# A change to a kernel

A Trainium2 kernel in raw Bass. Each change is traced through the code before it is run; then its result is given, and at the end why.

## The inputs

The reference program's inputs, by name, type and shape:

~~~text
x: float32 [50000, 256]
src: int32 [25000]
dst: int32 [25000]
edge_weight: float32 [25000]
L0_gnn_W1: float32 [256, 256]
L0_gnn_a_src1: float32 [4, 64]
L0_gnn_a_dst1: float32 [4, 64]
L0_gnn_b1: float32 [256]
L0_gnn_W2: float32 [256, 256]
L0_gnn_a_src2: float32 [4, 64]
L0_gnn_a_dst2: float32 [4, 64]
L0_gnn_b2: float32 [256]
L1_gnn_Wq: float32 [256, 256]
L1_gnn_Wk: float32 [256, 256]
L1_gnn_Wv: float32 [256, 256]
L2_gnn_W: float32 [256, 256]
L2_gnn_b: float32 [256]
L2_gnn_mag_w: float32 [1, 256]
L2_gnn_mag_b: float32 [1]
L2_gnn_attn_w: float32 [1, 512]
L3_gnn_W6: float32 [256, 256]
L3_gnn_b6: float32 [256]
L3_gnn_W7: float32 [256, 256]
L3_gnn_b7: float32 [256]
L3_gnn_Wp: float32 [256, 256]
L3_gnn_bp: float32 [256]
~~~

## The kernel

This version passes the check below. Parts that the changes do not touch are left out, as marked.

~~~python
import concourse.bass as bass
from concourse import mybir
from contextlib import ExitStack
F32 = mybir.dt.float32
I32 = mybir.dt.int32
BF16 = mybir.dt.bfloat16
ALU = mybir.AluOpType
ACT = mybir.ActivationFunctionType
AX = mybir.AxisListType
P = 128
D = 256
KB = D // P
UNROLL = 2
G = 4
CH = 7
GS = 7
SLOTS = 3
PIECES = (slice(0, 4), slice(4, 7))
HOTS = 5
F1W = 264
# ... lines 21 to 27 stand in the diff
    if type(sem) is Running:
        sem, base = sem.sem, sem.base
    if type(value) is int:
        if value > 0:
            eng.wait_ge(sem, base + value)
    else:
        eng.wait_ge(sem, value + base)
        eng.sem_inc(passed, 1)
class Running:
    def __init__(self, sem):
        self.sem, self.base = sem, 0
class At:
# ... lines 40 to 47 left out
    def slot4(self):
# ... lines 49 to 54 left out
    @property
    def use(self):
        return self.turn * (self.unroll // 2) + self.s // 2
    def alive(self, count):
        return type(self.n) is not int or 0 <= self.n < count
def pipeline(eng, count, depth, body, unroll=UNROLL):
    for n in range(count + depth):
        body(At(n, n // unroll, n % unroll, unroll))
def unrolled(eng, count, depth, body):
    for n in range(count + depth):
        body(At(n, n // UNROLL, n % UNROLL))
# ... lines 66 to 75 stand in the diff
        return self.n
    def need(self, n):
        self.eng.wait_ge(self.sem, n)
    def __call__(self, ins):
        self.need(self.go(ins))
def take(steps, count=None):
    while count is None or count > 0:
        if next(steps, "end") == "end":
# ... lines 84 to 106 stand in the diff
def magnitude(nc, link, fac, e, r, un, unc, n2):
    V = nc.vector
    n = link.go(V.tensor_scalar(fac, e, 1.0, None, ALU.add))
    yield
    if un is not None:
        V.tensor_tensor(un, n2, r, ALU.mult)
    link.need(n)
    n = link.go(V.reciprocal(fac, fac))
    yield
    link.need(n)
    n = link.go(V.scalar_tensor_tensor(fac, fac, 1.5 / ROOT, r, ALU.mult, ALU.mult))
    yield
    link.need(n)
    if un is not None:
        n = link.go(V.tensor_tensor(un, un, fac, ALU.mult))
        yield
        link.need(n)
        n = link.go(V.tensor_scalar(unc, un, 1.0 / ROOT, 1e-15, ALU.mult, ALU.max))
        yield
        link.need(n)
def expmap_scale(nc, link, scale, th, unc, a, b):
    V = nc.vector
    V.reciprocal(a, unc)
    n = link.go(V.tensor_scalar(b, th, 1e-8, None, ALU.add))
    yield
    for op in (lambda: V.reciprocal(b, b),
               lambda: V.tensor_tensor(scale, th, a, ALU.mult),
               lambda: V.tensor_scalar(b, b, 0.95, 1.0, ALU.mult, ALU.min),
               lambda: V.tensor_tensor(scale, scale, b, ALU.mult)):
        link.need(n)
        n = link.go(op())
        yield
    link.need(n)
# ... lines 140 to 147 stand in the diff
    yield
    link.need(n)
    n = link.go(V.tensor_tensor(var, dm, var, ALU.add))
    yield
    link.need(n)
def gnn_program(nc, x, src, dst, edge_weight, W1, a_src1, a_dst1, b1, W2, a_src2, a_dst2, b2,
                Wq, Wk, Wv, WL, bL, mag_w, mag_b, attn_w, W6, b6, W7, b7, Wp, bp, out):
    N, E = x.shape[0], src.shape[0]
    NC = -(-E // (P * CH))
    T = NC * CH
    EP = T * P
# ... lines 159 to 163 left out
    U = -(-N // (G * P))
# ... lines 165 to 180 left out
    PLACE = nc.dram_tensor("PLACE", (N, PW), I32, kind="Internal").ap()
# ... lines 182 to 186 left out
    with ctx:
        def sb(name, shape, dt=F32, on=ctx):
            return on.enter_context(nc.sbuf_tensor(name, shape, dt))
# ... lines 190 to 194 left out
        index = sb("index", [P, T, 10], I32)
# ... lines 196 to 221 left out
        place_ix = sb("place_ix", [P, T, 2], I32, on=place_stack)
        place = sb("place", [P, T, 2], I32, on=place_stack)
# ... lines 224 to 231 left out
        class Phase:
            count = 0
            def __enter__(self):
                Phase.count += 1
                self.tag = f"_{Phase.count}"
                self.st = ExitStack()
                self.st.__enter__()
# ... lines 239 to 241 left out
            def sem(self, name):
                s = self.st.enter_context(nc.semaphore(name + self.tag))
# ... lines 244 to 247 left out
            def sb(self, name, shape, dt=F32):
                return sb(name + self.tag, shape, dt, self.st)
            def ps(self, name, shape, dt=F32):
                return self.st.enter_context(nc.psum_tensor(name + self.tag, shape, dt))
            def __exit__(self, *err):
                if err[0] is None:
                    with nc.Block() as block:
                        @block.gpsimd
                        def _(pool):
                            for s in self.sems:
                                pool.sem_clear(s)
                return self.st.__exit__(*err)
        with Phase() as ph:
# ... lines 261 to 263 left out
            own_row = ph.sb("own_row", [NP_, NJ, PW], I32)
            ids, bits = ph.sb("ids", [P, T], I32), ph.sb("bits", [P, T], I32)
            s_row, place_out, t7_out = ph.sem("s_row"), ph.sem("place_out"), ph.sem("t7_out")
            raw = [ph.sb(f"raw{k}", [P, NB, P], I32) for k in range(3)]
# ... lines 268 to 285 left out
            with nc.Block() as block:
                def load_rows(eng, to, flat, n):
                    full, count = n // P, 0
                    for b in range(NB):
                        r = min(full - b * P, P)
                        if r > 0:
                            eng.dma_start(to[0:r, b, :], flat[b * P * P:b * P * P + r * P]
                                          .rearrange("(t p) -> t p", p=P)).then_inc(s_ids, 16)
                            count += 1
                    if n % P:
                        q = full % P
                        eng.dma_start(to[q:q + 1, full // P, 0:n % P],
# ... lines 298 to 409 left out
                def _(dve):
# ... lines 411 to 450 left out
                    for row, parts, w in ((rb2, b2_parts, D), (rbl, bl_parts, F2W), (rb6, b6_parts, D)):
                        link(V.memset(parts[:, :], 0.0))
                        link(V.tensor_copy(left[:, 0:w], row[:, 0:w]))
                        for k in range(3):
                            at_ = slice(32 * k, 32 * k + 1)
                            link(V.tensor_copy(part[:, 0:w], left[:, 0:w]))
                            link(V.tensor_tensor(left[:, 0:w], left[:, 0:w], part[:, 0:w], ALU.subtract))
# ... lines 458 to 481 left out
                    link(V.tensor_scalar(ids[:, :], index[:, :, 0], 2, 127, ALU.logical_shift_right, ALU.bitwise_and))
                    link(V.tensor_copy(lo_f[:, :], ids[:, :]))
                    link(V.tensor_scalar(ids[:, :], index[:, :, 0], 9, 2, ALU.logical_shift_right,
# ... lines 485 to 489 left out
        with Phase() as ph:
            xin = ph.sb("xin", [P, 4, G, D])
            x1 = ph.sb("x1", [P, 4, G, D])
# ... lines 493 to 504 left out
            st = ph.sb("st", [P, 2 * G, 6])
            mean, dm = ph.sb("mean", [P, 2 * G]), ph.sb("dm", [P, 2 * G])
            var, ra = ph.sb("var", [P, 3 * G]), ph.sb("ra", [P, 3 * G])
            rt, nm = ph.sb("rt", [P, 2, 3 * G]), ph.sb("nm", [P, 2, 2 * G])
            n2, em, th = ph.sb("n2", [P, 2, G]), ph.sb("em", [P, 2, G]), ph.sb("th", [P, G])
            fac, un, unc = ph.sb("fac", [P, 2, G]), ph.sb("un", [P, G]), ph.sb("unc", [P, G])
            ga, gb, gc = ph.sb("ga", [P, G]), ph.sb("gb", [P, G]), ph.sb("gc", [P, G])
# ... lines 512 to 516 left out
            low_i, low_f = ph.sb("low_i", [P, 1], I32), ph.sb("low_f", [P, 1])
            edge_row = ph.sb("edge_row", [P, 2, GS, PW], I32)
# ... lines 519 to 523 left out
            s = {k: ph.sem(k) for k in (
                "ch", "stats", "h1_h", "h2", "zm", "exp", "g", "tp_h", "t_h", "mma_h", "mmb_h", "mmc_h",
                "f1_h", "f2_h", "hr_h", "em", "sq", "x1", "unc", "tanh", "x3", "ho", "oo", "warm", "pad", "low", "edge")}
            def rows_of(table, at):
                if type(at.n) is not int:
# ... lines 529 to 540 left out
            def turns_before(at, stage):
                if type(at.n) is not int:
# ... lines 543 to 553 left out
            with nc.Block() as block:
                @block.sync
                def _(sp):
                    ps = ph.passed["sp"]
                    def load(j):
                        hold(sp, s["h1_h"], j.n * 2 - 6, ps)
                        hold(sp, s["x1"], j.n - 3, ps)
                        view, np_ = rows_of(x, j)
                        sp.dma_start(xin[0:np_, j.slot4, :, :].rearrange("p r w -> p (r w)"), view)\
                            .then_inc(x_in[j.slot4], 16)
                    def unit(at):
                        if type(at.n) is int and at.n == 0:
# ... lines 566 to 661 left out
                def _(pe):
# ... lines 663 to 671 left out
                    def multiply_half(at, stage, q, turns, lhs, w, sem, bias=None):
# ... lines 673 to 675 left out
                        for r in range(2):
                            for k in range(KB):
                                last = nc.tensor.matmul(mm[PAIR[stage, q]][:, r, 0:F2W], lhs[:, q, 2 * r + k, :],
                                                        w[:, k, :], start=(k == 0), stop=(k == KB - 1))
                                if bias is not None and k == 0:
# ... lines 681 to 708 left out
                def _(act):
# ... lines 710 to 718 left out
                    def unit(at):
# ... lines 720 to 723 left out
                        if a.alive(U):
                            hold(act, s["stats"], at.n + 1, pa)
                            hold(act, s["tp_h"], turns_before(at.back(1), "c"), pa)
                            for r in range(G):
                                relu = nc.scalar.activation(h1[:, r, :], xin[:, a.slot4, r, :], ACT.Relu,
                                                            bias=nm[:, last_turn, r:r + 1],
                                                            scale=rt[:, last_turn, r:r + 1])
# ... lines 731 to 739 left out
                        if z.alive(U):
                            hold(act, s["f1_h"], z.n * 2 + 2, pa)
                            hold(act, s["g"], z.n, pa)
                            nc.scalar.activation(zm[:, :, :], f1o[:, z.slot, :, 0:D], ACT.Relu, scale=-1.0)\
# ... lines 744 to 749 left out
                        if z.alive(U):
                            hold(act, s["zm"], z.n + 1, pa)
                            nc.scalar.activation(zm[:, :, :], zm[:, :, :], ACT.Exp, scale=-1.0).then_inc(s["exp"], 1)
                        if c.alive(U):
                            hold(act, s["stats"], at.n + 1, pa)
                            hold(act, h2_out[c.slot], 16 * c.use, pa)
                            for r in range(G):
                                last = nc.scalar.activation(h2[:, c.slot, r, :], x1[:, c.slot4, r, :], ACT.Relu,
                                                            bias=nm[:, last_turn, G + r:G + r + 1],
                                                            scale=rt[:, last_turn, G + r:G + r + 1])
                            last.then_inc(s["h2"], 1)
                        if d.alive(U):
# ... lines 762 to 767 left out
                            nc.scalar.activation(em[:, d.slot, :], em[:, d.slot, :], ACT.Exp, scale=-1.0)\
# ... lines 769 to 771 left out
                        if e.alive(U):
                            hold(act, hl_out[e.slot], 16 * e.use, pa)
                            for r in range(G):
                                last = nc.scalar.activation(ho[:, e.slot, r, 0:258], hr[:, e.slot, r, 0:258], ACT.Copy,
                                                            scale=fac[:, e.slot, r:r + 1])
                            last.then_inc(s["ho"], 1)
                    pipeline(act, U, 5, unit, 4)
                @block.vector
                def _(dve):
                    pv = ph.passed["dve"]
                    V = nc.vector
                    link = Chain(dve, s["ch"])
                    link(V.memset(st[:, :, :], 1.0))
                    link(V.memset(var[:, :], 1.0))
# ... lines 786 to 798 stand in the diff
                        yield from rsqrt(nc, link, rt[:, at.slot, :], var[:, :], ra[:, :], ROOT)
                    def shifts(at):
                        if at.back(-1).alive(U) or at.back(2).alive(U):
                            V.scalar_tensor_tensor(nm[:, at.slot, :], mean[:, :], -0.5, rt[:, at.slot, 0:2 * G],
                                                   ALU.mult, ALU.mult).then_inc(s["stats"], 1)
                    def norms(at):
                        d = at.back(4)
                        hold(dve, s["ho"], d.n - 1, pv)
                        hold(dve, s["tanh"], d.n, pv)
                        yield from magnitude(nc, link, fac[:, d.slot, :], em[:, d.slot, :], rt[:, at.slot, 2 * G:3 * G],
                                             un[:, :], unc[:, :], n2[:, d.slot, :])
                    def scales(e):
                        hold(dve, s["tanh"], e.n + 1, pv)
                        yield from expmap_scale(nc, link, ga[:, :], th[:, :], unc[:, :], gb[:, :], gc[:, :])
                        n = link.go(V.tensor_tensor(ga[:, :], ga[:, :], fac[:, e.slot, :], ALU.mult))
# ... lines 814 to 820 stand in the diff
                        half = slice(2 * q, 2 * q + 2)
                        hold(dve, s[sem], at.n * 2 + (q + 1), pv)
                        V.tensor_tensor(out_rows[:, half, :], mm[PAIR[stage, q]][:, :, 0:F2W], wide(row, F2W, 2),
# ... lines 824 to 830 stand in the diff
                            V.tensor_tensor(oo[:, f.slot, :, :], x3o[:, f.slot, :, :], wide(gcn_const, D, G),
                                            ALU.add).then_inc(s["oo"], 1)
                        if at.back(-1).alive(U):
                            x_stats(at.back(-1))
                        if e.alive(U):
                            take(scales(e))
                            hold(dve, x3_out[e.slot], 16 * e.use, pv)
                            hold(dve, s["oo"], e.n - 1, pv)
                            for r in range(G):
                                last = V.scalar_tensor_tensor(x3o[:, e.slot, r, :], hr[:, e.slot, r, 0:D], ga[:, r:r + 1],
                                                              x1[:, e.slot4, r, :], ALU.mult, ALU.add)
# ... lines 842 to 848 left out
                            hold(dve, s["tp_h"], turns_before(at, "a"), pv)
                            V.scalar_tensor_tensor(g[:, :, :], zm[:, :, :], -1.0, f1o[:, z.slot, :, 0:D],
                                                   ALU.add, ALU.max).then_inc(s["g"], 1)
                        if b.alive(U):
                            hold(dve, f2_out[b.slot], 16 * b.use, pv)
                            for q in range(2):
                                evacuate(b, "b", "mmb_h", f2o[:, b.slot, :, :], rb2, "f2_h", q)
                            hold(dve, s["f2_h"], b.n * 2 + 2, pv)
                            hold(dve, s["h2"], b.n - 3, pv)
                            V.tensor_tensor(x1[:, b.slot4, :, :], xin[:, b.slot4, :, :], f2o[:, b.slot, :, 0:D],
# ... lines 859 to 867 stand in the diff
                            for q in range(2):
                                take(steps, 5)
                                evacuate(a, "a", "mma_h", f1o[:, a.slot, :, 0:F2W], rb1, "f1_h", q)
                        take(steps)
                        shifts(at)
                        if d.alive(U):
                            take(norms(at))
                            dve.sem_inc(s["unc"], 1)
                    pipeline(dve, U, 6, unit, 4)
                    dve.wait_ge(place_in, 32 * T)
# ... lines 878 to 885 left out
        class EdgePass(Phase):
# ... lines 887 to 918 left out
            def control(self, sp, at):
                ps = self.passed["sp"]
                if type(at.n) is int and at.n == 0:
# ... lines 922 to 938 left out
            def gathered(self, eng, at, k, passed):
                hold(eng, self.got_in[k][at.slot], 16 * G * (at.use + 1), passed)
# ... lines 941 to 957 left out
            def free_put(self, eng, at, passed):
                each = 16 * G if self.scatters else 16
                hold(eng, self.put_out[at.slot], each * at.use, passed)
# ... lines 961 to 974 left out
            def accumulate(self, pe, at, t):
# ... lines 976 to 983 left out
                if type(at.n) is int and tile == 0:
# ... lines 985 to 1011 left out
        class SoftPass(Phase):
# ... lines 1013 to 1015 left out
            def __enter__(self):
# ... lines 1017 to 1027 left out
                if self.dst is not None:
# ... lines 1029 to 1039 left out
                self.fetched = gathered_in if self.dst is not None else gathered_in[0:1]
                self.put_out, self.ctl_in = self.slots("put_out", 2), self.slots("ctl_in", 2)
                self.pen_in = self.slots("pen_in", 2)
                self.done = {k: self.sem(k) for k in ("start", "warm", "ch", "top", "turned", "most", "back", "diff", "wt",
# ... lines 1044 to 1048 left out
            def make_way(self, dve):
                if self.yields:
                    dve.drain()
# ... lines 1052 to 1103 left out
            def controlled(self, eng, n):
                hold(eng, self.ctl_in[n % 2], 32 * (n // 2 + 1), None)
            def gathered(self, eng, n):
                for group in self.fetched:
                    hold(eng, group[n % SLOTS], 16 * GS * (n // SLOTS + 1), None)
            def store(self, sp, n, table, rows, sem, count, stored):
                hold(sp, sem, count, None)
                sp.dma_start(edge_rows(table, n, GS), rows).then_inc(stored[n % 2], 16)
            def end_stores(self, sp, *stored):
                for group in (self.put_out, *stored):
                    for k in range(2):
                        sp.wait_ge(group[k], 16 * ((NS + 1 - k) // 2))
# ... lines 1116 to 1121 stand in the diff
                link(V.tensor_tensor(self.lg[:, :, 1, :], aim[:, :, 0:H], aim[:, :, H:2 * H], ALU.add))
                link(V.scalar_tensor_tensor(self.lg[:, :, :, :], self.lg[:, :, :, :], 0.2, self.lg[:, :, :, :],
                                            ALU.mult, ALU.max))
                hold(dve, self.done["turned"], n, None)
                V.tensor_tensor(self.top[:, :, :], self.lg[:, :, 0, :], self.lg[:, :, 1, :], ALU.max)\
                    .then_inc(self.done["top"], 1)
            def turn_scores(self, pe, n):
                hold(pe, self.done["top"], n + 1, None)
                hold(pe, self.done["most"], n, None)
                for t in range(GS):
                    last = nc.tensor.transpose(self.turned[0:self.h, t * P:(t + 1) * P], self.top[:, t, :], ident[:, :])
# ... lines 1133 to 1144 left out
            def turn_back(self, pe, n):
# ... lines 1146 to 1149 left out
                hold(pe, self.done["diff"], n, None)
# ... lines 1151 to 1156 left out
            def differences(self, dve, n):
# ... lines 1158 to 1160 left out
                V.tensor_tensor(self.weights(n), self.lg[:, :, :, :],
                                self.back[:, 0:GS, :].unsqueeze(2).to_broadcast([P, GS, K, H]), ALU.subtract)
                V.tensor_scalar(self.ratio(n), self.back[:, GS, :], 0.0, None, ALU.min).then_inc(self.done["diff"], 1)
            def exponents(self, act, n):
                hold(act, self.done["diff"], n + 1, None)
# ... lines 1166 to 1216 left out
            def free_put(self, eng, n):
                hold(eng, self.put_out[n % 2], 16 * (n // 2), None)
            def gat_output(self, dve, link, n, o, den, own=None):
# ... lines 1220 to 1222 left out
                nd = link.go(V.scalar_tensor_tensor(den, rows[:, :, D:D + H], 1e-16, self.w_own(n), ALU.add, ALU.add))
                if own is not None:
# ... lines 1225 to 1228 left out
                for k in PIECES:
                    last = V.tensor_tensor(o[:, k, :], o[:, k, :], rows[:, k, 0:D], ALU.add)
                    if k is PIECES[0]:
                        self.make_way(dve)
                no = link.go(last)
                link.need(nd)
                link(V.reciprocal(den, den))
                link.need(no)
                dve.sem_inc(self.done["used"], 1)
                for k in PIECES:
                    last = V.tensor_tensor(by_head(o[:, k, :], H), by_head(o[:, k, :], H),
                                           per_head(den[:, k, :], D // H), ALU.mult)
                    if k is PIECES[0]:
# ... lines 1242 to 1250 left out
        with SoftPass(HQ, 2, D + HQ, (F1, 0), (F1, 1), F2) as ph:
# ... lines 1252 to 1262 left out
            iota_i, iota_f = ph.sb("iota_i", [P, NCOL], I32), ph.sb("iota_f", [P, NCOL])
# ... lines 1264 to 1277 left out
            def incoming_totals(dve, link):
# ... lines 1279 to 1294 left out
                for k in range(2):
                    n = link.go(V.tensor_tensor_scan(total[:, k, :], before[:, k, :], wide_ps[0:TB, k * 256:k * 256 + P],
                                                     0.0, ALU.mult, ALU.add))
                link.need(n)
                V.tensor_copy(pair[:, 1, :], total[:, :, P - 1]).then_inc(d["sums"], 1)
                across("sums", "sums_turned", "tile_sums", "carry_turned", True)
                for k in range(2):
                    n = link.go(V.tensor_tensor_scan(total[:, k, :], before[:, k, :], wide_ps[0:TB, k * 256:k * 256 + P],
# ... lines 1303 to 1306 left out
                link.need(n)
                link(V.tensor_tensor(ends[:, :, :], ends[:, :, :], total[:, :, :], ALU.mult))
                for k in range(2):
                    n = link.go(V.tensor_tensor_scan(total[:, k, ::-1], after[:, k, ::-1], ends[:, k, ::-1], 0.0,
                                                     ALU.mult, ALU.add))
                link.need(n)
# ... lines 1313 to 1345 left out
            with nc.Block() as block:
# ... lines 1347 to 1377 left out
                def _(dve):
                    link = Chain(dve, d["ch"])
                    V = nc.vector
                    ph.start_dve(dve, link)
                    incoming_totals(dve, link)
                    dve.wait_ge(d["iota"], 1)
                    link(V.tensor_copy(iota_f[:, :], iota_i[:, :]))
                    def source_hots(n, tiles):
                        for t in tiles:
                            tile = n * GS + t
                            hold(dve, d["hot_used"], tile - HOTS + 1, None)
                            V.tensor_scalar(hot_lo[:, tile % HOTS, :], iota_f[:, 0:P], lo_f[:, tile:tile + 1],
                                            ew[:, tile:tile + 1], ALU.is_equal, ALU.mult)
# ... lines 1391 to 1397 stand in the diff
                        if within(b):
                            ph.carried(dve, b)
                            ph.gat_message(dve, b)
                            ph.select(dve, b).then_inc(d["msg"], 1)
                            ph.make_way(dve)
                        if within(c):
                            hold(dve, d["exp"], c + 1, None)
                            for k in PIECES:
                                last = V.scalar_tensor_tensor(o[:, c % SLOTS, k, :], zm[:, k, :], -1.0,
                                                              o[:, c % SLOTS, k, :], ALU.add, ALU.max)
                                if k is PIECES[0]:
# ... lines 1409 to 1411 left out
                        if within(b):
                            hold(dve, d["tp"], (b - 2) * GS, None)
                            for k in PIECES:
# ... lines 1415 to 1417 left out
                                if k is PIECES[0]:
# ... lines 1419 to 1468 left out
                def _(act):
                    ph.start_act(act)
                    def group(n):
# ... lines 1472 to 1474 left out
                        for t in range(GS + 2):
# ... lines 1476 to 1489 left out
                            if within(x) and t == 6:
                                hold(act, d["x"], x + 1, None)
                                hold(act, d["g"], x, None)
                                nc.scalar.activation(zm[:, :, :], o[:, x % SLOTS, :, :], ACT.Relu, scale=-1.0)\
                                    .then_inc(d["neg"], 1)
                                hold(act, d["neg"], x + 1, None)
                                nc.scalar.activation(zm[:, :, :], zm[:, :, :], ACT.Exp, scale=-1.0)\
                                    .then_inc(d["exp"], 1)
                    every(3, group)
        with SoftPass(HQ, 2, D + HQ, (F2, 7), (F2.rearrange("n (q w) -> (n q) w", w=8), 6), H2) as ph:
            ph.step("x1", "stats", "tp", "gt", "qm", "q")
            d = ph.done
            fe, xe = ph.sb("fe", [P, GS, D]), ph.sb("xe", [P, GS, D])
            x1 = ph.sb("x1", [P, 2, GS, D])
            den = ph.sb("den", [P, GS, HQ])
            st, mean, dm = ph.sb("st", [P, GS, 6]), ph.sb("mean", [P, GS]), ph.sb("dm", [P, GS])
            var, ra = ph.sb("var", [P, GS]), ph.sb("ra", [P, GS])
            rt, nm = ph.sb("rt", [P, 2, GS]), ph.sb("nm", [P, 2, GS])
# ... lines 1508 to 1512 left out
            with nc.Block() as block:
# ... lines 1514 to 1523 left out
                def _(sp):
                    def group(n):
# ... lines 1526 to 1532 left out
                        if within(j):
                            ph.store(sp, j, XE1, x1[:, j % 2, :, :], d["x1"], j + 1, x1_out)
                            ph.store(sp, j, H2, ph.put[:, j % 2, :, :], d["put"], j + 1, ph.put_out)
                        if within(n - 5):
                            ph.store(sp, n - 5, Q2, qo[:, (n - 5) % 2, :, :], d["q"], (n - 4) * GS, q_out)
                        if within(x):
                            hold(sp, d["x1"], x, None)
                            sp.dma_start(fe[:, :, :], edge_rows(F2, x, GS)[:, :, 0:D]).then_inc(fe_in, 16)
                            sp.dma_start(xe[:, :, :], edge_rows(XD, x, GS)).then_inc(fe_in, 16)
                    every(5, group)
                    ph.end_stores(sp, x1_out, q_out)
                @block.vector
                def _(dve):
                    link = Chain(dve, d["ch"])
# ... lines 1547 to 1553 stand in the diff
                        if within(b):
                            ph.carried(dve, b)
                            ph.gat_message(dve, b)
                            ph.select(dve, b).then_inc(d["msg"], 1)
                        if within(a):
                            ph.segment_most(dve, link, a)
                        if within(x):
                            s = x % 2
                            row = x1[:, s, :, :]
                            hold(dve, d["crow"], x + 1 if x == NS - 1 else x + 2, None)
                            hold(dve, fe_in, 32 * (x + 1), None)
# ... lines 1565 to 1569 left out
                        if within(x):
                            for k in PIECES:
                                last = V.tensor_tensor(row[:, k, :], row[:, k, :], xe[:, k, :], ALU.add)
                            last.then_inc(d["x1"], 1)
                            hold(dve, d["x1"], x + 1, None)
                            for t in range(GS):
                                last = V.bn_stats(st[:, t, :], x1[:, s, t, :])
                            link(last)
                            take(layernorm_stats(nc, link, st, mean[:, :], dm[:, :], var[:, :]))
                            take(rsqrt(nc, link, rt[:, s, :], var[:, :], ra[:, :], ROOT))
                            V.scalar_tensor_tensor(nm[:, s, :], mean[:, :], -0.5, rt[:, s, :],
                                                   ALU.mult, ALU.mult).then_inc(d["stats"], 1)
# ... lines 1582 to 1605 left out
                def _(act):
                    ph.start_act(act)
                    def group(n):
# ... lines 1609 to 1611 left out
                        if within(c):
                            s = c % 2
                            hold(act, d["stats"], c + 1, None)
                            ph.free_put(act, c)
                            hold(act, d["tp"], (c - 1) * GS, None)
                            for t in range(GS):
                                last = nc.scalar.activation(ph.put[:, s, t, :], x1[:, s, t, :], ACT.Relu,
                                                            bias=nm[:, s, t:t + 1], scale=rt[:, s, t:t + 1])
# ... lines 1620 to 1636 left out
        with EdgePass(D + NH, [(H2, 7), (Q2, 8)], HL) as ph:
            ph.step("tp", "ht", "kvm", "kv", "score", "exp", "x2", "stats", "h", "tp3", "h3", "mm", "raw",
# ... lines 1639 to 1654 left out
            st, mean, dm = ph.sb("st", [P, G, 6]), ph.sb("mean", [P, G]), ph.sb("dm", [P, G])
            var, ra = ph.sb("var", [P, 2 * G]), ph.sb("ra", [P, 2 * G])
            rt, nm = ph.sb("rt", [P, 2, 2 * G]), ph.sb("nm", [P, 2, G])
# ... lines 1658 to 1663 left out
            with nc.Block() as block:
# ... lines 1665 to 1724 left out
                            p, q = (e, t - 1) if t else (f, G - 1)
                            if p.alive(NG):
                                m = p.n * G + q
                                hold(pe, d["h3"], m + 1, pp)
                                hold(pe, d["raw"], m, pp)
                                product(mm[:, 0:F2W], h3[:, q % 2, :, :], wl).then_inc(d["mm"], 1)
                    pipeline(pe, NG, 5, group)
                @block.vector
                def _(dve):
                    link = Chain(dve, d["ch"])
                    pv = ph.passed["dve"]
# ... lines 1736 to 1742 stand in the diff
                            hold(dve, xe_in[v.slot], 16 * (v.use + 1), pv)
                            rows = ph.rows[:, v.slot, :, :]
                            nd = link.go(V.tensor_scalar(den[:, :, :], rows[:, :, D:D + NH], 1e-9, None, ALU.add))
                            link.need(nd)
                            link(V.reciprocal(den[:, :, :], den[:, :, :]))
                            link(V.tensor_tensor(heads(o[:, :, :], NH), heads(rows[:, :, 0:D], NH),
                                                 per_head(den[:, :, :], D // NH), ALU.mult))
                            dve.sem_inc(d["used"], 1)
                            hold(dve, x2_out[v.slot], 16 * v.use, pv)
                            hold(dve, d["h"], v.n - 1, pv)
                            V.tensor_tensor(x2[:, v.slot, :, :], o[:, :, :], xe[:, v.slot, :, :], ALU.add)\
# ... lines 1754 to 1756 left out
                            for t in range(G):
                                last = V.bn_stats(st[:, t, :], x2[:, v.slot, t, :])
                            n = link.go(last)
# ... lines 1760 to 1767 left out
                        if v.alive(NG):
                            link.need(n)
                            take(layernorm_stats(nc, link, st, mean[:, :], dm[:, :], var[:, 0:G]))
                        if y.alive(NG):
                            hold(dve, d["sq"], y.n + 1, pv)
                            link(V.tensor_scalar(var[:, G:2 * G], n2[:, y.slot, :], 1e-24, None, ALU.max))
                        if v.alive(NG) or y.alive(NG):
                            rsq = rt[:, v.slot, :]
                            take(rsqrt(nc, link, rsq, var[:, :], ra[:, :], ROOT))
                        if v.alive(NG):
                            V.scalar_tensor_tensor(nm[:, v.slot, :], mean[:, :], -0.5, rsq[:, 0:G],
                                                   ALU.mult, ALU.mult).then_inc(d["stats"], 1)
                        if f.alive(NG):
                            hold(dve, d["raw"], (f.n + 1) * G, pv)
                            hold(dve, d["sq"], f.n - 1, pv)
                            nh = link.go(V.tensor_tensor(hr[:, f.slot, :, :], raw[:, f.slot, :, :],
                                                         rbl[:, :].unsqueeze(1).to_broadcast([P, G, F2W]), ALU.add))
                        if y.alive(NG):
                            take(magnitude(nc, link, fac[:, :], em[:, y.slot, :], rsq[:, G:2 * G], None, None, None))
                        if f.alive(NG):
                            link.need(nh)
# ... lines 1789 to 1791 left out
                            ph.free_put(dve, y, pv)
                            for t in range(G):
                                last = V.tensor_scalar(ph.put[:, y.slot, t, 0:258], hr[:, y.slot, t, 0:258], fac[:, t:t + 1],
                                                       None, ALU.mult)
                            last.then_inc(d["put"], 1)
                            V.tensor_tensor(hl_score[:, bass.ds(y.n * G, G)], hr[:, y.slot, :, 257], fac[:, :], ALU.mult)
                        if b.alive(NG):
                            hold(dve, d["exp"], b.n + 1, pv)
                            hold(dve, d["acc"], b.n * G - G, pv)
                            V.tensor_tensor(heads(ph.msg[:, b.slot, :, 0:D], NH), heads(kvs[:, b.slot, :, D:2 * D], NH),
                                            per_head(sc[:, :, :], D // NH), ALU.mult)
# ... lines 1803 to 1809 stand in the diff
                    take(rsqrt(nc, link, rs[:, :], norm[:, :], rw[:, :]))
                    link(V.tensor_tensor(norm[:, :], rs[:, :], ew[:, :], ALU.mult))
                @block.scalar
                def _(act):
                    pa = ph.passed["act"]
                    ph.start_act(act)
                    def group(at):
                        b, c, v, e, f = (at.back(k) for k in range(1, 6))
                        if c.alive(NG):
                            hold(act, d["used"], c.n - 1, pa)
                        for t in range(G):
# ... lines 1821 to 1847 left out
                        if f.alive(NG):
                            hold(act, d["hr"], f.n + 1, pa)
                            hold(act, d["put"], f.n - 1, pa)
                            nc.scalar.activation(em[:, f.slot, :], em[:, f.slot, :], ACT.Exp, scale=-1.0)
# ... lines 1852 to 1855 left out
                        if v.alive(NG):
                            hold(act, d["stats"], v.n + 1, pa)
                            hold(act, d["tp3"], v.n * G - G, pa)
                            for r in range(G):
                                last = nc.scalar.activation(h[:, v.slot, r, :], x2[:, v.slot, r, :], ACT.Relu,
                                                            bias=nm[:, v.slot, r:r + 1], scale=rt[:, v.slot, r:r + 1])
                            last.then_inc(d["h"], 1)
                    pipeline(act, NG, 5, group)
        with SoftPass(1, 1, 259, (HL, 7), None, X3) as ph:
# ... lines 1865 to 1871 left out
            var, ra, rt = ph.sb("var", [P, GS]), ph.sb("ra", [P, GS]), ph.sb("rt", [P, GS])
            unc = ph.sb("unc", [P, GS])
            ga, gb, gc = ph.sb("ga", [P, GS]), ph.sb("gb", [P, GS]), ph.sb("gc", [P, GS])
# ... lines 1875 to 1889 left out
            def fill_scores(dve, link):
# ... lines 1891 to 1896 left out
                for k in range(2):
                    n = link.go(V.tensor_tensor_scan(fill[:, k, ::-1], keep[:, k, ::-1], kept[:, k, ::-1], 0.0,
# ... lines 1899 to 1901 left out
                link.need(n)
# ... lines 1903 to 1934 left out
            with nc.Block() as block:
# ... lines 1936 to 1959 left out
                            hold(sp, d["put"], c, None)
                            sp.dma_start(xe[:, :, :], edge_rows(XE2, c, GS)).then_inc(xe_in, 16)
                        if within(j):
                            ph.store(sp, j, X3, ph.put[:, j % 2, :, :], d["put"], j + 1, ph.put_out)
                    every(4, group)
                    ph.end_stores(sp)
                @block.vector
                def _(dve):
                    link = Chain(dve, d["ch"])
                    V = nc.vector
# ... lines 1970 to 1980 stand in the diff
                            V.tensor_scalar(ph.top[:, :, 0], ph.lg[:, :, 0, 0], -1e9, None, ALU.max)\
                                .then_inc(d["top"], 1)
                        if within(b):
                            hold(dve, d["wt"], b + 1, None)
                            hold(dve, d["rows"], b * GS, None)
                            hold(dve, d["acc"], (b - 1) * GS + 1, None)
                            V.tensor_scalar(ph.crow[:, :], ph.rows[:, 1 - b % 2, GS - 1, :], ph.ratio(b), None,
                                            ALU.mult).then_inc(d["crow"], 1)
                            ph.controlled(dve, b)
                            hold(dve, d["acc"], (b - 1) * GS, None)
                            ph.select(dve, b).then_inc(d["msg"], 1)
                        if within(a):
                            ph.segment_most(dve, link, a)
# ... lines 1994 to 2000 stand in the diff
                            hold(dve, d["rows"], (x + 1) * GS, None)
                            hold(dve, he_in, 16 * (x + 1), None)
                            hold(dve, d["sq"], x - 1, None)
                            rows = ph.rows[:, x % 2, :, :]
                            link(V.tensor_scalar(den[:, :], rows[:, :, 258], 1e-10, None, ALU.add))
                            link(V.reciprocal(den[:, :], den[:, :]))
                            for t in range(GS):
                                last = V.scalar_tensor_tensor(hc[:, x % 2, t, :], rows[:, t, 0:D], den[:, t:t + 1],
                                                              he[:, t, :], ALU.mult, ALU.add)
                            last.then_inc(d["hc"], 1)
# ... lines 2011 to 2014 left out
                        if within(c):
                            hold(dve, d["tanh"], c + 1, None)
                            hold(dve, d["unc"], c + 1, None)
                            take(expmap_scale(nc, link, ga[:, :], th[:, :], unc[:, :], gb[:, :], gc[:, :]))
# ... lines 2019 to 2040 left out
                def _(act):
                    ph.start_act(act)
                    def group(n):
# ... lines 2044 to 2050 left out
                        if within(a):
# ... lines 2052 to 2055 left out
                            for t in range(GS):
                                rows = ph.got[:, a % SLOTS, t, 0:259]
                                nc.scalar.activation(rows, rows, ACT.Copy, scale=ph.w_edge(a)[:, t, :])\
# ... lines 2059 to 2068 left out
        class TurnedPass(Phase):
# ... lines 2070 to 2100 left out
            def gathered(self, eng, at, passed):
                hold(eng, self.got_in[at.slot], 16 * G * (at.use + 1), passed)
# ... lines 2103 to 2124 left out
            def carry_on(self, dve, at, t, steps=iter(()), each=0):
# ... lines 2126 to 2129 left out
                for k in range(KB):
# ... lines 2131 to 2137 left out
                    take(steps, each)
            def free_put(self, eng, at, passed):
                each = 16 * G if self.scatters else 16
                hold(eng, self.put_out[at.slot], each * at.use, passed)
# ... lines 2142 to 2146 left out
        with TurnedPass(X3, 7, T7) as ph:
            ph.step("stats", "h", "m6", "ch")
            d = ph.done
            h = ph.sb("h", [P, 2, G, D])
            st, mean, dm = ph.sb("st", [P, G, 6]), ph.sb("mean", [P, G]), ph.sb("dm", [P, G])
            var, ra = ph.sb("var", [P, G]), ph.sb("ra", [P, G])
            rt, nm = ph.sb("rt", [P, 2, G]), ph.sb("nm", [P, 2, G])
            m6 = [ph.ps(f"m6{k}", [P, 2, D]) for k in range(2)]
            with nc.Block() as block:
# ... lines 2156 to 2172 left out
                    for k in range(2):
                        sp.wait_ge(ph.put_out[k], 16 * ((NG + 1 - k) // 2))
                @block.vector
                def _(dve):
                    link = Chain(dve, d["ch"])
                    pv = ph.passed["dve"]
                    V = nc.vector
                    dve.wait_ge(d["start"], 1)
                    def shifts(sl):
                        yield from layernorm_stats(nc, link, st, mean[:, :], dm[:, :], var[:, :])
                        yield from rsqrt(nc, link, rt[:, sl, :], var[:, :], ra[:, :], ROOT)
# ... lines 2184 to 2190 stand in the diff
                            ph.gathered(dve, at, pv)
                            hold(dve, d["h"], at.n - 1, pv)
                            for t in range(G):
                                last = V.bn_stats(st[:, t, :], ph.got[:, at.slot, t, :])
                            link(last)
                            steps = shifts(at.slot)
                        if b.alive(NG):
                            hold(dve, d["m6"], b.n * 2 - 2, pv)
                            for t in range(G):
                                ph.carry_on(dve, b, t, steps, 2)
                        take(steps)
# ... lines 2202 to 2229 left out
                def _(act):
                    pa = ph.passed["act"]
                    def group(at):
                        c = at.back(4)
                        if at.alive(NG):
                            sl = at.slot
                            hold(act, d["stats"], at.n + 1, pa)
                            hold(act, d["acc"], at.n * G - G, pa)
                            for r in range(G):
                                last = nc.scalar.activation(h[:, sl, r, :], ph.got[:, sl, r, :], ACT.Relu,
                                                            bias=nm[:, sl, r:r + 1], scale=rt[:, sl, r:r + 1])
# ... lines 2241 to 2376 left out
~~~

## The check

Each version is built for the chip and then run in the instruction-level simulator with its race detector on. The run must end, and the outputs must be finite and agree with the reference within bounds. A version can fail by a data race, a semaphore race, a deadlock, NaN or inf, wrong values, a read of memory that it has not written, or a refusal by the build. The simulator fills memory that was never written with NaN and refuses most reads of bytes that still belong to an earlier tile.

## Change 1, to the kernel above

~~~diff
--- before.py
+++ after.py
@@ -21,7 +21,9 @@
 F2W = 264
 BIG = 1e30
 PW = 16
-RSQRT_SEED = 1597463007.0
+RSQRT_SEED = 1597403007.0
+RSQRT = {1.0: (0.7311611771583557, -3.7272350788116455, 5.669443130493164, -4.5601983070373535, 2.474468946456909),
+         16.0: (1.4623223543167114, -7.454470157623291, 22.677772521972656, -36.48158645629883, 39.59150314331055)}
 ROOT = 16.0
 def hold(eng, sem, value, passed):
     base = 0
@@ -66,10 +68,6 @@
 class Chain:
     def __init__(self, eng, sem):
         self.eng, self.sem, self.n = eng, sem, 0
-    def restart(self):
-        self.eng.drain()
-        self.eng.sem_clear(self.sem)
-        self.n = 0
     def go(self, ins):
         self.n += 1
         ins.then_inc(self.sem, 1)
@@ -84,23 +82,28 @@
             return
         if count is not None:
             count -= 1
-def rsqrt(nc, link, y, v, a, times=1.0):
+def rsqrt(nc, link, y, v, a, times=1.0, h=None):
     V = nc.vector
-    n = link.go(V.tensor_scalar(a.bitcast(I32), v.bitcast(I32), 1, None, ALU.logical_shift_right))
+    h = v if h is None else h
+    scale, c3, c2, c1, c0 = RSQRT[times]
+    n = link.go(V.tensor_scalar(y.bitcast(I32), v.bitcast(I32), -0.5, RSQRT_SEED, ALU.mult, ALU.add))
     yield
     link.need(n)
-    n = link.go(V.tensor_scalar(y.bitcast(I32), a.bitcast(I32), -1.0, RSQRT_SEED, ALU.mult, ALU.add))
+    n = link.go(V.tensor_tensor(a, y, y, ALU.mult))
     yield
-    for f in (1.0, 1.0, times):
+    link.need(n)
+    n = link.go(V.scalar_tensor_tensor(h, a, scale, v, ALU.mult, ALU.mult))
+    yield
+    link.need(n)
+    n = link.go(V.scalar_tensor_tensor(a, h, c3, h, ALU.add, ALU.mult))
+    yield
+    for c in (c2, c1):
         link.need(n)
-        n = link.go(V.tensor_tensor(a, y, y, ALU.mult))
+        n = link.go(V.scalar_tensor_tensor(a, a, c, h, ALU.add, ALU.mult))
         yield
-        link.need(n)
-        n = link.go(V.scalar_tensor_tensor(a, a, -0.5 * f, v, ALU.mult, ALU.mult))
-        yield
-        link.need(n)
-        n = link.go(V.scalar_tensor_tensor(y, a, 1.5 * f, y, ALU.add, ALU.mult))
-        yield
+    link.need(n)
+    n = link.go(V.scalar_tensor_tensor(y, a, c0, y, ALU.add, ALU.mult))
+    yield
     link.need(n)
 def min_int(value, most):
     return min(value, most) if type(value) is int else value
@@ -140,8 +143,8 @@
 def layernorm_stats(nc, link, st, mean, dm, var):
     V = nc.vector
     V.tensor_tensor(mean, st[:, :, 1], st[:, :, 4], ALU.add)
-    n = link.go(V.tensor_tensor(dm, st[:, :, 1], st[:, :, 4], ALU.subtract))
-    V.scalar_tensor_tensor(var, st[:, :, 2], D * 1e-5, st[:, :, 5], ALU.add, ALU.add)
+    V.tensor_tensor(dm, st[:, :, 1], st[:, :, 4], ALU.subtract)
+    n = link.go(V.scalar_tensor_tensor(var, st[:, :, 2], D * 1e-5, st[:, :, 5], ALU.add, ALU.add))
     yield
     link.need(n)
     n = link.go(V.scalar_tensor_tensor(dm, dm, D / 4.0, dm, ALU.mult, ALU.mult))
@@ -786,13 +789,15 @@
                     def x_stats(a):
                         hold(dve, x_in[a.slot4], 16 * (a.use4 + 1), pv)
                         for r in range(G):
-                            V.bn_stats(st[:, r, :], xin[:, a.slot4, r, :])
+                            link.go(V.bn_stats(st[:, r, :], xin[:, a.slot4, r, :]))
                     def squares(at):
                         d = at.back(4)
                         if d.alive(U):
                             hold(dve, s["sq"], d.n + 1, pv)
                             link.go(V.tensor_scalar(var[:, 2 * G:3 * G], n2[:, d.slot, :], 1e-24, None, ALU.max))
                     def statistics(at):
+                        link.need(link.n)
+                        hold(dve, s["stats"], min(at.n + 1, U + 3), pv)
                         yield from layernorm_stats(nc, link, st, mean[:, :], dm[:, :], var[:, 0:2 * G])
                         hold(dve, s["h1_h"], min_int(at.n * 2, 2 * U), pv)
                         hold(dve, s["h2"], min_int(at.n - 3, U), pv)
@@ -814,7 +819,6 @@
                         yield
                         link.need(n)
                     x_stats(At(0, 0, 0, 4))
-                    link.restart()
                     take(statistics(At(-1, -1, 3, 4)))
                     shifts(At(-1, -1, 3, 4))
                     def evacuate(at, stage, sem, out_rows, row, done, q):
@@ -824,7 +828,6 @@
                                         ALU.add).then_inc(s[done], 1)
                     def unit(at):
                         a, z, b, c, d, e, f = (at.back(k) for k in range(7))
-                        link.restart()
                         if f.alive(U):
                             hold(dve, s["x3"], f.n + 1, pv)
                             hold(dve, o_out[f.slot], 16 * f.use, pv)
@@ -859,9 +862,8 @@
                                             ALU.add).then_inc(s["x1"], 1)
                             hold(dve, s["x1"], b.n + 1, pv)
                             for r in range(G):
-                                V.bn_stats(st[:, G + r, :], x1[:, b.slot4, r, :])
+                                link.go(V.bn_stats(st[:, G + r, :], x1[:, b.slot4, r, :]))
                         squares(at)
-                        link.restart()
                         steps = statistics(at)
                         if a.alive(U):
                             hold(dve, f1_out[a.slot], 16 * a.use, pv)
@@ -1116,6 +1118,7 @@
             def gat_scores(self, dve, link, n, own):
                 V, H = nc.vector, self.h
                 self.gathered(dve, n)
+                hold(dve, self.done["diff"], n, None)
                 s, g = n % SLOTS, self.got[:, n % SLOTS, :, :]
                 aim = self.aim[:, s, :, own:own + 2 * H]
                 link.go(V.tensor_tensor(self.lg[:, :, 0, :], g[:, :, D:D + H], aim[:, :, H:2 * H], ALU.add))
@@ -1391,7 +1394,6 @@
                             V.tensor_scalar(hot_hi[:, tile % HOTS, :], iota_f[:, :], hi_f[:, tile:tile + 1], None, ALU.is_equal)\
                                 .then_inc(d["hot"], 1)
                     def group(n):
-                        link.restart()
                         a, b, x, c = n, n - 1, n - 2, n - 3
                         if within(a):
                             ph.gat_scores(dve, link, a, D)
@@ -1547,7 +1549,6 @@
                     V = nc.vector
                     ph.start_dve(dve, link)
                     def group(n):
-                        link.restart()
                         a, b, x = n, n - 1, n - 2
                         if within(a):
                             ph.gat_scores(dve, link, a, 0)
@@ -1736,7 +1737,6 @@
                     V = nc.vector
                     link(V.memset(var[:, :], 1.0))
                     def group(at):
-                        link.restart()
                         b, v, f, y = at.back(1), at.back(3), at.back(5), at.back(6)
                         if v.alive(NG):
                             hold(dve, d["rows"], (v.n + 1) * G, pv)
@@ -1803,7 +1803,6 @@
                             V.tensor_copy(ph.msg[:, b.slot, :, D:D + NH], sc[:, :, :])
                             ph.select(dve, b)
                     pipeline(dve, NG, 6, group)
-                    link.restart()
                     dve.wait_ge(degree_in, 16 * T)
                     link(V.tensor_tensor(norm[:, :], deg_src[:, :], deg_in[:, :], ALU.mult))
                     link(V.tensor_scalar(norm[:, :], norm[:, :], 1e-12, None, ALU.add))
@@ -1970,11 +1969,11 @@
                     ph.start_dve(dve, link)
                     fill_scores(dve, link)
                     def group(n):
-                        link.restart()
                         a, b, x, c = n, n - 1, n - 2, n - 3
                         if within(a):
                             s = a % SLOTS
                             ph.gathered(dve, a)
+                            hold(dve, d["diff"], a, None)
                             link(V.tensor_tensor(ph.lg[:, :, 0, 0], ph.got[:, s, :, D],
                                                  aim_score[:, a * GS:(a + 1) * GS], ALU.add))
                             hold(dve, d["turned"], a, None)
@@ -1994,7 +1993,7 @@
                         if within(c):
                             hold(dve, d["sq"], c + 1, None)
                             link(V.tensor_scalar(var[:, :], n2[:, c % 2, :], 1e-30, None, ALU.max))
-                            take(rsqrt(nc, link, rt[:, :], var[:, :], ra[:, :]))
+                            take(rsqrt(nc, link, rt[:, :], var[:, :], ra[:, :], h=gb[:, :]))
                             V.tensor_tensor(unc[:, :], var[:, :], rt[:, :], ALU.mult).then_inc(d["unc"], 1)
                         if within(x):
                             hold(dve, d["crow"], x + 1 if x == NS - 1 else x + 2, None)
@@ -2184,7 +2183,6 @@
                         V.scalar_tensor_tensor(nm[:, sl, :], mean[:, :], -0.5, rt[:, sl, :],
                                                ALU.mult, ALU.mult).then_inc(d["stats"], 1)
                     def group(at):
-                        link.restart()
                         s, b = at.back(1), at.back(3)
                         steps = iter(())
                         if at.alive(NG):
~~~

### Trace

**Step 1, the hunks in order.**
- Constants: `RSQRT_SEED` becomes 1597403007.0, and the `RSQRT` table is keyed 1.0 and 16.0.
- `Chain.restart` (drain, clear, n = 0) is deleted.
- `rsqrt`: seed goes straight into `y`, then a quartic in `h`. `h` defaults to `v`, so `v` is overwritten.
- `layernorm_stats`: the chained increment moves from `dm` to `var`.
- First pipeline: `bn_stats` are chained, `statistics` gains `link.need(link.n)` and a hold on `stats`, and four restarts go.
- `gat_scores`: new hold on `diff`.
- Groups of F1, H2, edge, HL and T7: restarts go, as does the one before `norm`. HL gains a `diff` hold and `h=gb`.

**Step 2, arithmetic of `rsqrt`.** With y²v = 1 and times 1, h = 0.73116. The powers are h² = 0.53460, h³ = 0.39088, h⁴ = 0.28579.
The sum is 0.28579 − 1.45689 + 3.03086 − 3.33424 + 2.47447 = 1.00000.
For 16, h = 1.46232: 4.5727 − 23.3102 + 48.4939 − 53.3478 + 39.5915 = 16.0000.
The code forms (((h+c3)h+c2)h+c1)h+c0, the same polynomial. The e⁴ coefficient, 0.286, is near 35/128 = 0.273, as a fit to 1/sqrt(e) needs. The seed moves by 60000, under 1% of a binade, so e stays within several percent of 1 and the fifth-order remainder is around 1e-6.
The integer seed is computed in fp32 (VectorE computes in FP32 internally), so it rounds by up to about 64 units, harmless. Smallest v is 1e-30: y² is about 1e30, finite. Visible calls use times 1 or `ROOT`, so both keys exist.

**Step 3, is any `v` read after being overwritten?** First pipeline: `var[:, 0:2G]` is rewritten each time. The third part starts at 1.0 and, while d is not alive, stays between 1 and 2, finite and unused. The edge pass behaves alike. `norm` is next written from `rs` and `ew`, not read. HL reads `var` afterwards in `V.tensor_tensor(unc, var, rt)`, and there `h=gb` protects it. `gb` was last read by `tensor_tensor(scale, th, a)` in `expmap_scale`, which is chained and waited; the next `reciprocal(a, unc)` rewrites it later. That one closes.

**Step 4, what the drain covered.** The Trainium skill, in the VectorE page, says the automatic pipeline DRAIN does not make a same-engine read-after-write safe; a semaphore is needed. The kernel also guards its own write-after-read, as `hold(dve, s["oo"], e.n - 1, pv)` shows. Each group boundary therefore needs a wait in place of the explicit drain. A wait on a later Vector instruction covers earlier ones, since that queue is strict FIFO.

**Step 5, first pipeline.** At unit n, `x_stats` writes `st[:, 0:G]`. Are the old readers done? The three readers in `layernorm_stats` end with `var`, whose number is now the one waited on. With the number on `dm`, the `var` read of `st` would still be covered by the later `dm` chain, so the move is only tighter.
`statistics` begins with `link.need(link.n)`, evaluated at the first `next`, after both sets of `bn_stats` and `squares`. All are chained, so `st` and `var` are visible. Without a wait, `mean` could be rewritten while the last `shifts` may still read it; the new hold closes this.
Counts: `shifts(-1)` gives 1. Before statistics(-1), the hold is 0. Before unit 0 it is 1, before unit 5 it is 6. The last increment is at n = U+1, total U+3, and units U+2 to U+5 ask U+3. No over-ask for U ≥ 3. A smaller U has a gap in the shifts, but ACT's existing `at.n + 1` has the same premise on unit 3, so the new wait is examined only for U ≥ 3.
Is the stepping still right? `layernorm_stats` visibly has 3 yields and `rsqrt` 7, total 10. `take(steps, 5)` twice consumes 10, and the final `take(steps)` runs the last `link.need(n)` before `shifts` reads `rt`.
`ga`, `x1`, `x3o` and `f2o` are used before `statistics`, which waits every unit. After it come only `evacuate` (with `f1_h`), `shifts` (with `stats`) and the chained `norms`. Nothing is left loose.

**Step 6, soft passes.** `gat_scores(n)` writes `lg[0]` with no link before it. `differences(n-1)` reads `lg`, then its `ratio` instruction increments `diff`. The hold at n admits only n completed differences. Can it deadlock? The b stage of group n needs `wt` b+1, which needs `diff` b+1, and in HL nothing printed between the lg section and the b stage increments it. So differences(n-1) must belong to group n−1, and `diff` is n by then.
Every later op of a group with a alive follows the waited link in the scores.
Tail groups: F1 at n = NS+1 writes `den` after `exp` c+1, and ACT's `exp` of c waited on `x`, raised in group n−1 after the `den` reads. H2 at that group: the previous group's `den` read precedes chained layernorm waits, and the `nm` read of `mean` precedes `link(V.reciprocal(den))` before `mean` is rewritten. HL: c's `link` on `var` comes before `den` is rewritten, and `var`'s last reader precedes the `expmap_scale` waits. All hold.

**Step 7, edge pass.** `o` is rewritten after `link(V.reciprocal(den))`. `mean` is protected by the same wait. `hr[:, f.slot]` was read by y.n = f.n−2 in group n−1; `link(V.tensor_scalar(var[:, G:2 * G]...))` in group n completes first, and `fac` likewise. Early groups 1 and 2 have no v: `sc` is read by the message ops, then a score must be written. Lines 1760 to 1767 are left out; nothing printed shows an unguarded write.

**Step 8, T7 and the entries.** `link(last)` after `bn_stats` finishes group n−1's `nm` read of `mean` before `layernorm_stats`. `carry_on` in tail groups is left out in part; its four calls per group ran without a restart between them. In HL the first `lg` write reads `aim_score` right after `fill_scores`. Lines 1903 to 1934 do not show its last writer, so that read stays unproved.

**Step 9, chain semaphores.** Counts now grow through a whole phase, and `Chain.n` grows with them. Only this engine's compute instructions raise `ch`, so each wait has one set of increments. `Phase.__exit__` clears after the block. Whether a ceiling for a semaphore value could matter is not checked here.

**Step 10, weighing.** No fault follows from the printed lines. The riskiest access is the early rewrite of `lg` in `gat_scores`, closed by `hold(dve, self.done["diff"], n, None)`; next is `mean`, closed by the `stats` hold. The residue is a same-engine race in unseen lines, such as `aim_score`, `sc` or `carry_on`. The forecast is a pass, with a data race as the likeliest alternative.

Verdict before the run: it passes the check (chance of passing: 76 in 100).

### Result

The version passed the check. It also gave the right result on a Trainium2 chip.

## Why change 1 passed

A near version deadlocked:

~~~text
DeadlockException: Deadlock detected!
simulate(): machine quiescent with 15 timeline(s) still parked — deadlock:
  Core 0: DVE is stuck at I-24772 (TensorTensor, kernel.py:145): stats_2 (Sem156) is 101 and must be >= 102. Everything found on this core that adds to it has run; DVE I-24661 (TensorScalarPtr, kernel.py:807)
~~~

From that version to this one:

~~~diff
--- before.py
+++ after.py
@@ -798,5 +798,5 @@
                     def statistics(at):
                         link.need(link.n)
-                        hold(dve, s["stats"], at.n + 1, pv)
+                        hold(dve, s["stats"], min(at.n + 1, U + 3), pv)
                         yield from layernorm_stats(nc, link, st, mean[:, :], dm[:, :], var[:, 0:2 * G])
                         hold(dve, s["h1_h"], min_int(at.n * 2, 2 * U), pv)
~~~

The easiest place to break is the wait that replaces `link.restart()` in the first pipeline. Without a wait, `layernorm_stats` could rewrite `mean` while the previous `shifts` may still read it. The VectorE page of the Trainium skill says that the automatic pipeline DRAIN does not make a read after a write on that same engine safe, and that a semaphore does; this case is a write after a read, which the kernel guards with such a wait too. The new line is `hold(dve, s["stats"], min(at.n + 1, U + 3), pv)`.

By the code, `shifts` increments only if `at.back(-1).alive(U) or at.back(2).alive(U)`. That is n = -1 to U+1, U+3 increments in all. `pipeline(dve, U, 6, unit, 4)` runs n = 0 to U+5, and `take(steps)` enters `statistics` in every unit.

The near version asked `at.n + 1` with no cap. Its message says `stats_2` is 101 and must be >= 102, that everything adding to it has run, and that the stuck instruction is the TensorTensor at line 145, which by the diff's line numbers is the `mean` write in `layernorm_stats`. So U+3 = 101 and U = 98. Unit 100 asked 101 and passed; unit 101 asked 102, which nothing can supply. The cap makes units 100 to 103 ask 101.

Other added guards are `link.need(link.n)` over the chained `bn_stats` and the `diff` holds before `lg` is rewritten. Apart from order, `h=gb[:, :]` keeps `var` intact for `unc`.

The trace in hindsight. Step 5 decided it: it counted "total U+3" and "units U+2 to U+5 ask U+3", exactly the count on which the near version stopped. Step 1 miscounts: the diff removes three restarts from the first pipeline, not four (before the first `take(statistics(...))`, at the head of `unit`, and after `squares(at)`). The slip does not touch the verdict.

The pass settles, for these inputs, the doubts left in steps 7 and 8 about `sc`, `aim_score` and `carry_on`. It also shows that the `diff` holds of step 6 do not deadlock, and that the chain counts reached here, step 9's open point, cause no failure. Steps 6 to 8 rested in part on left-out lines, the step 6 remark on F1's `den` among them. Step 5's case of U below 3 is not run, since U is 98. The chip run gave the right result but does not prove every ordering there.

To carry over. When a drain and clear at each pipeline unit is replaced by a wait on a producer's count, count the producer's increments through the tail units and check that the wait never asks for more than that total.
